# A change to a kernel

A Trainium2 kernel in raw Bass. Each change is traced through the code before it is run; then its result is given, and at the end why.

## The inputs

The reference program's inputs, by name, type and shape:

~~~text
L0_attn_a_x: float32 [2, 1024, 128]
L0_attn_a_time_maa_x: float32 [1, 1, 128]
L0_attn_a_time_maa_w: float32 [1, 1, 128]
L0_attn_a_time_maa_k: float32 [1, 1, 128]
L0_attn_a_time_maa_v: float32 [1, 1, 128]
L0_attn_a_time_maa_r: float32 [1, 1, 128]
L0_attn_a_maa_w1: float32 [128, 128]
L0_attn_a_maa_w2: float32 [4, 32, 128]
L0_attn_a_decay_w1: float32 [128, 64]
L0_attn_a_decay_w2: float32 [64, 128]
L0_attn_a_time_decay: float32 [1, 1, 128]
L0_attn_a_time_faaaa: float32 [1, 16, 1, 1, 8]
L0_attn_a_Wr: float32 [128, 128]
L0_attn_a_Wk: float32 [128, 128]
L0_attn_a_Wv: float32 [128, 128]
L0_attn_a_Wo: float32 [128, 128]
L0_attn_a_ln_g: float32 [128]
L0_attn_a_ln_b: float32 [128]
L0_attn_b_w_qkv: float32 [3072, 128]
L0_attn_b_w_out: float32 [128, 1024]
L0_attn_b_b_out: float32 [128]
L0_ffn_gate_w: float32 [128, 32]
L0_ffn_shared_gate_w: float32 [128, 256]
L0_ffn_shared_up_w: float32 [128, 256]
L0_ffn_shared_down_w: float32 [256, 128]
L0_ffn_routed_gate_w: float32 [32, 128, 256]
L0_ffn_routed_up_w: float32 [32, 128, 256]
L0_ffn_routed_down_w: float32 [32, 256, 128]
~~~

## The kernel

This version passes the check below. Parts that the changes do not touch are left out, as marked.

~~~python
from contextlib import ExitStack
from dataclasses import dataclass
import concourse.bass as bass
from concourse import mybir
F32 = mybir.dt.float32
BF16 = mybir.dt.bfloat16
I32 = mybir.dt.int32
U32 = mybir.dt.uint32
ALU = mybir.AluOpType
ACT = mybir.ActivationFunctionType
AX = mybir.AxisListType.X
P = 128
C = 128
BATCH = 2
SEQ = 1024
TOK = BATCH * SEQ
TILES = TOK // P
CHUNK = 512
CT = CHUNK // P
STEPS = TOK // CHUNK
HALVES = SEQ // CHUNK
EPS = 1e-5
ARENA = 23808
BACK_AT = ARENA - TOK
HEADS_A = 16
N_A = C // HEADS_A
DECAY = 64
MIX = 32
HEADS_B = 16
D_B = 64
PAIRS = HEADS_B * D_B // P
LEVELS = 5
QK = 3 * CHUNK
TILES_B = QK // P
EXPERTS = 32
INNER = 256
WROW = 2 * INNER + INNER // P * C
SLOT_ROWS = 32
# ... lines 39 to 44 stand in the diff
TABLE = EXPERTS * HALF_TILES
WARM_FIRST, WARM_BETWEEN = 2, 1
assert SLOTS >= TOK // SLOT_ROWS + EXPERTS - 1 and RUNS % 8 == 0
CONST = {}
_at = 0
for _n, _w in [("ident", P), ("half", TILES), ("head_ones", P), ("later", P), ("expert_rank", EXPERTS),
               ("tile_reset", EXPERTS * TILES), ("slot_no", SLOTS), ("tile_start", TILES),
               ("mask_causal", 32), ("mask_block", 32), ("pick", N_A * P)]:
    CONST[_n] = (_at, _w)
    _at += _w
CONST_COLS = _at
class Chain:
    def __init__(self, eng, sem):
        self.eng, self.sem, self.n, self.moving = eng, sem, 0, 0
    def __call__(self, ins):
        ins.then_inc(self.sem, 1)
        self.n += 1
        self.eng.wait_ge(self.sem, self.moving + self.n)
    def enter(self, i, per):
        self.moving, self.start, self.per = i * per, self.n, per
    def leave(self, times):
        assert self.n - self.start == self.per, (self.n - self.start, self.per)
        self.moving, self.n = 0, self.start + self.per * times
def hybrid_block(nc, w, out):
    with ExitStack() as ctx:
        def sb(name, shape, dt=F32):
            return ctx.enter_context(nc.sbuf_tensor(name, shape, dt))
        def sem(name):
            return ctx.enter_context(nc.semaphore(name))
        psum = ctx.enter_context(nc.psum_tensor("psum", [P, 8 * 512], F32))
        bank = [psum[:, i * 512:i * 512 + 512] for i in range(8)]
        experts = sb("experts", [P, EXPERTS * WROW])
        x_tok = sb("x_tok", [P, TOK])
        const = sb("const", [P, CONST["pick"][0]])
        vectors = sb("vectors", [P, 9])
        gate_w = sb("gate_w", [P, EXPERTS])
        shared_up = sb("shared_up", [P, 2 * INNER])
        shared_down = sb("shared_down", [P, INNER // P * C])
        zeros = sb("zeros", [P, C])
        place_col = sb("place_col", [P, 2])
        spare = sb("spare", [P, RUNS])
        exact_bf = sb("exact_bf", [P, 2 * P], BF16)
        ones_bf, later_bf = exact_bf[:, 0:P], exact_bf[:, P:2 * P]
        attend_bf = sb("attend_bf", [P, 2 * P], BF16)
        mask_bf, pair_bf = attend_bf[:, 0:P], attend_bf[:, P:2 * P]
        masks = sem("masks")
        stat = sb("stat", [P, 4 * CT])
        arena = sb("arena", [P, ARENA])
        used = [0]
        def carve(n):
            at = used[0]
            used[0] += n
            assert used[0] <= ARENA, used[0]
            return arena[:, at:at + n]
        def constant(name):
            at, width = CONST[name]
            return const[:, at:at + width]
        ident = constant("ident")
        (maa_x, maa_w, maa_k, maa_v, maa_r, t_decay, faaaa, ln_g, ln_b) = (vectors[:, i:i + 1] for i in range(9))
        sorted_x = [nc.dram_tensor(f"sorted_x{k}", (RUNS * P, ROW), F32, kind="Internal").ap() for k in range(2)]
        y_tok = nc.dram_tensor("y_tok", (TOK + RUNS * P, C), F32, kind="Internal").ap()
        loaded, loaded_later, loaded_turned = sem("loaded"), sem("loaded_later"), sem("loaded_turned")
        loaded_x, loaded_experts = [sem(f"loaded_x{c}") for c in range(STEPS)], sem("loaded_experts")
        loaded_weights = sem("loaded_weights")
        ids = sem("ids")
        zero_row, zeroed, stored = sem("zero_row"), sem("zeroed"), sem("stored")
        dve_chain, act_chain, pool_chain = sem("dve_chain"), sem("act_chain"), sem("pool_chain")
        ln_var, ln_rstd = sem("ln_var"), sem("ln_rstd")
        def tiles_of(ap):
            return ap.rearrange("p (a b) -> p a b", b=C)
        def over(col):
            return col.unsqueeze(2).to_broadcast([P, CT, C])
        mean, var, rstd = (stat[:, CT * i:CT * i + CT] for i in range(3))
        def norm_first(dve, chain, src, centred, square):
            chain(dve.reduce_sum(mean, src, AX))
            chain(dve.scalar_tensor_tensor(tiles_of(centred), over(mean), -1.0 / C, src, ALU.mult, ALU.add))
            chain(dve.tensor_tensor(square, centred, centred, ALU.mult))
            chain(dve.reduce_sum(var, tiles_of(square), AX))
            dve.tensor_scalar(var, var, 1.0 / C, EPS, ALU.mult, ALU.add).then_inc(ln_var, 1)
        def norm_last(dve, centred, target, n):
# ... lines 125 to 144 left out
        a_bn, a_stats = carve(CT * 6), [[carve(2 * CT) for _ in range(STEPS)] for _ in range(2)]
        a_rstd, a_shift = ([[carve(CT) for _ in range(STEPS)] for _ in range(2)] for _ in range(2))
        a_xn, a_yn = carve(CHUNK), carve(CHUNK)
        F_ROWS_AT, F_SMALL_AT = used[0], ARENA - 400
        a_x = [carve(CHUNK + 1) for _ in range(2)]
        a_xx, a_mix, a_th = carve(CHUNK), carve(CHUNK), carve(CHUNK)
        a_t = [carve(CHUNK) for _ in range(4)]
        F_ROWS_END = used[0]
        a_d = carve(CHUNK)
        a_k, a_v, a_r = ([carve(CHUNK) for _ in range(2)] for _ in range(3))
        TABLES_AT = used[0]
        a_kv = [carve(CHUNK) for _ in range(4)]
        TABLES_END = used[0]
        a_g = [carve(CHUNK) for _ in range(4)]
        a_state = carve(N_A * (CHUNK + 1)).rearrange("p (m t) -> p m t", m=N_A)
        a_ruk, a_diag, a_y, a_ynt = (carve(CHUNK) for _ in range(4))
        assert used[0] <= F_SMALL_AT, used[0]
        s = {n: sem("a_" + n) for n in (
            "heads weights mixers turned_v spread rows_in rows decay_in decay_mean decay_exp var rstd shift var_y rstd_y shift_y xn xt xs xx "
# ... lines 164 to 173 left out
        def a_pe(pe):
# ... lines 175 to 220 left out
            def spread_rows(c, q):
                if q == 0:
                    pe.wait_ge(s["rows"], 1)
# ... lines 224 to 229 left out
                for j in range(HALF):
                    if q == 0 and j == HALF - 1:
                        pe.wait_ge(s["mix"], min(c + 2, STEPS))
                    rows = slice(32 * j, 32 * j + 32)
                    i = pe.matmul(WIDE[j][:, :], a_rows[rows, q * P:q * P + P], a_v[c % 2][rows, :], start=True, stop=True)
# ... lines 235 to 272 left out
            def warm(columns, times=1):
                for _ in range(times):
# ... lines 275 to 299 left out
            def keep_busy(c, n):
                after(pe, s["y"], c)
                for _ in range(n):
                    pe.matmul(YB[:, :], ident, wrkvo, start=True, stop=True)
            def keep_busy_last(n):
                pe.wait_ge(s["kv"], N_A * STEPS)
                for _ in range(n):
# ... lines 307 to 370 left out
        def a_act(act):
# ... lines 372 to 457 left out
            def heads_and_rows():
# ... lines 459 to 461 left out
                act.activation(a_rows, DECAYS[:, 0:2 * P], ACT.Copy).then_inc(s["rows"], 1)
            def masks_in():
                act.wait_ge(loaded_later, LATER_LOADS * 16)
                act.wait_ge(masks, 1)
                for n, name in enumerate(("mask_causal", "mask_block")):
                    for j in range(4):
                        rows, at = slice(32 * j, 32 * j + 32), 64 * n + j % 2 * 32
                        act.activation(mask_bf[rows, at:at + 32], constant(name)[rows, :], ACT.Copy)
# ... lines 470 to 613 left out
        def a_dve(dve):
# ... lines 615 to 669 left out
            def own_rows():
# ... lines 671 to 675 left out
                chain(dve.tensor_scalar(spare[:, :], constant("slot_no")[:, 0:RUNS], float(P), float(TOK), ALU.mult, ALU.add))
# ... lines 677 to 743 left out
        f_gated = [carve(CHUNK) for _ in range(2)]
        f_h = [carve(CHUNK) for _ in range(2)]
        f_slot_col, f_slot_row = carve(1), carve(SLOTS)
# ... lines 747 to 766 left out
        f_picks = [carve(TABLE) for _ in range(2)] + [carve(HALF_TILES)]
# ... lines 768 to 773 left out
        f_slot_at, f_row = sb("slot_at", [P, SLOTS], I32), sb("row", [P, TILES], U32)
        f_to = sb("to", [P, RUNS], U32)
        f_gx = [carve(ROW) for _ in range(8)]
        f_gxt = [carve(P) for _ in range(2)]
        f_sg, f_sh = ([a[:, i * INNER:i * INNER + INNER] for i in range(2)] for a in f_gated)
        f_sht = [f_h[0][:, i * INNER:i * INNER + INNER] for i in range(2)]
        f_gy = [carve(C) for _ in range(4)]
        f_w = [carve(WROW) for _ in range(6)]
        f_w_act, f_w_dve = ([carve(WROW) for _ in range(5)] for _ in range(2))
        assert used[0] <= F_SMALL_AT, used[0]
        EARLY, EARLY_TILES, EARLY_AT = 2, 2 * CT, used[0] - WROW
# ... lines 785 to 795 left out
        f_bn, f_stats = carve(CT * 6), [carve(2 * CT) for _ in range(STEPS)]
        f_rstd, f_shift = ([carve(CT) for _ in range(STEPS)] for _ in range(2))
# ... lines 798 to 800 left out
        signals = ("ids shift xn xn_last xt xt_copied logits best scored scaled counts placed slot_col slot_row rows shared gated h y_shared down "
                   "gx_t gxt gu sg sh sh_t sht y y_copied to w_act w_dve").split()
        t = {n: sem("f_" + n) for n in signals}
        PER = {n: RUNS for n in signals}
        PER.update({n: STEPS for n in "shift xn xt xt_copied logits best scaled y_shared down".split()})
        PER.update(shift=STEPS - 1, xn=STEPS - 1)
        PER.update({n: 2 for n in "ids counts placed".split()})
        PER.update(scored=3)
        PER.update({n: 1 for n in "xn_last slot_col slot_row rows".split()})
        PER.update(shared=4 * STEPS, gated=2 * STEPS, h=2 * STEPS)
# ... lines 811 to 816 left out
        def rows_bank(k, c):
            if k == 0:
                return bank[(2, 1, 1, 0)[c]]
            return ring("rows", c, 0) if c < EARLY else bank[c % 2]
        def logits_bank(k, c, chunks=1):
            if k == 1 and c < EARLY:
                return ring("logits", c, 0)[:, 0:CT * EXPERTS]
            at = c % 2 * CT * EXPERTS if k == 1 else 0
            return (bank[0] if k == 1 else rows_bank(k, c))[:, at:at + chunks * CT * EXPERTS]
# ... lines 826 to 868 left out
        def route(dve, chain, k, c, chunks, between=lambda: None):
# ... lines 870 to 888 left out
            at = c % 2 * CT
            dve.tensor_tensor(one_hot_of(c // 2).rearrange("p (e i) -> p i e", e=EXPERTS)[:, at:at + chunks * CT, :],
# ... lines 891 to 906 left out
        def front_scale(pool, k, c):
            front_done(pool, k, "xt", c + 1)
            front_done(pool, k, "scored", 2 if c < EARLY else 3)
            rows = rows_of(k, c)
            pool.tensor_tensor(rows, rows, part_of(f_score, c).unsqueeze(2).to_broadcast([P, CT, C]), ALU.mult)\
# ... lines 912 to 955 left out
            before, a = half_of(k, 0), half_of(k, 1)
            front_done(dve, k, "counts", 2)
            start = by(a.counts)[:, :, 0]
            chain(dve.tensor_tensor(start, start, before.over, ALU.add))
            chain(dve.tensor_tensor_scan(a.upto, tile_reset, a.counts, 0.0, ALU.mult, ALU.add))
            whole_slots(dve, chain, a)
            chain(dve.tensor_tensor_scan(a.taken, a.slots, zeros[:, 0:EXPERTS], before.taken[:, EXPERTS - 1:EXPERTS],
                                         ALU.add, ALU.add))
            chain(dve.tensor_tensor(a.first, a.taken, a.slots, ALU.subtract))
            chain(dve.tensor_tensor(a.jump, a.first, before.taken, ALU.subtract))
            chain(dve.tensor_tensor(a.place, a.upto, a.rank, ALU.add))
            chain(dve.scalar_tensor_tensor(by(a.upto), by(a.place), 0.0, spread(a.jump), ALU.is_ge, ALU.mult))
            chain(dve.tensor_tensor(a.place, a.place, a.upto, ALU.add))
            chain(dve.tensor_tensor(by(a.place), by(a.place), spread(before.taken), ALU.add))
            row_numbers(dve, chain, a, 1)
            chain(dve.tensor_scalar(before.cmp[:, 0:EXPERTS], before.taken, place_col[:, 1:2], None, ALU.is_le))
            chain(dve.reduce_sum(before.cmp[:, EXPERTS:], before.cmp[:, 0:EXPERTS], AX))
            chain(dve.scalar_tensor_tensor(before.cmp[:, EXPERTS:], before.cmp[:, EXPERTS - 1:EXPERTS], -float(EXPERTS), before.cmp[:, EXPERTS:],
                                           ALU.mult, ALU.add))
            chain(dve.tensor_scalar(before.cmp[:, 0:EXPERTS], a.taken, place_col[:, 1:2], None, ALU.is_le))
            chain(dve.reduce_sum(f_slot_col, before.cmp, AX))
            dve.tensor_scalar(f_slot_col, f_slot_col, EXPERTS - 1.0, None, ALU.min).then_inc(t["slot_col"], 1)
        LATE = (1, 1)
        def shared_in(pe, k, c):
            front_done(pe, k, "h", 2 * c)
            for n in (0, 2, 1, 3):
                pe.matmul(bank[2 + n][:, :], shared_up[:, n * P:n * P + P], turned_rows(k, c),
                          start=True, stop=True).then_inc(t["shared"], 1)
        def shared_out(pe, k, c):
            front_done(pe, k, "h", 2 * c + 2)
            front_done(pe, k, "down", c)
            front_done(pe, k, "placed", 1)
            for i in range(CT):
                for half in range(2):
                    mm = pe.matmul(bank[6][:, i * C:i * C + C], f_h[half][:, i * P:i * P + P],
                                   shared_down[:, half * C:half * C + C], start=(half == 0), stop=(half == 1))
            mm.then_inc(t["y_shared"], 1)
        def gate_shared(act, k, c, n):
            front_done(act, k, "shared", 4 * c + 2 * n + 1)
            front_done(act, k, "h", 2 * (c - 1) + n + 1)
            act.activation(f_gated[n], bank[2 + n][:, :], ACT.Silu).then_inc(t["gated"], 1)
        def product_shared(dve, k, c):
            front_done(dve, k, "y_shared", c)
            for n in range(2):
                front_done(dve, k, "shared", 4 * c + 2 * n + 2)
                front_done(dve, k, "gated", 2 * c + n + 1)
                dve.tensor_tensor(f_h[n], f_gated[n], bank[4 + n][:, :], ALU.mult).then_inc(t["h"], 1)
        def add_shared(dve, k, c):
            chunk = x_tok[:, c * CHUNK:c * CHUNK + CHUNK]
            front_done(dve, k, "y_shared", c + 1)
            dve.tensor_tensor(chunk, chunk, bank[6][:, :], ALU.add).then_inc(t["down"], 1)
        def f_pe(pe, k):
            def done(eng, name, count):
                if count > 0:
                    eng.wait_ge(t[name], PER[name] * k + count)
            late = LATE[k]
            if k == 0:
                front_logits(pe, k, 2)
                for _ in range(4):
                    pe.matmul(rows_bank(k, 3)[:, :], ident, shared_up[:, :], start=True, stop=True)
                front_turn(pe, k, 3)
                front_logits(pe, k, 3)
                shared_out(pe, k, 0)
            else:
                front_turn(pe, k, 2)
                front_turn(pe, k, 3)
                front_logits(pe, k, 2)
                front_logits(pe, k, 3)
                shared_out(pe, k, 0)
            count_tokens(pe, k, 1)
            shared_in(pe, k, late)
            done(pe, "slot_col", 1)
            pe.matmul(bank[7][0:1, 0:P], f_slot_col, ident, start=True, stop=True).then_inc(t["slot_row"], 1)
            shared_out(pe, k, late)
            for c in range(late + 1, STEPS):
                shared_in(pe, k, c)
                shared_out(pe, k, c)
            done(pe, "placed", 2)
            done(pe, "down", STEPS)
            done(pe, "rows", 1)
# ... lines 1036 to 1042 stand in the diff
            def turn_in(s):
                pe.wait_ge(slot_in[s % 8], 16 * (RUNS // 8 * k + s // 8 + 1))
# ... lines 1045 to 1052 stand in the diff
                    mm = pe.matmul(bank[2 + s % 2][rows, :], f_gxt[s % 2][:, rows], weights, start=True, stop=True)
                mm.then_inc(t["gu"], 1)
            def turn_h(s):
                done(pe, "sh", s + 1)
                for half in range(2):
                    part = slice(half * P, half * P + P)
                    mm = pe.transpose(bank[4 + s % 2][:, part], f_sh[s % 2][:, part], ident)
# ... lines 1060 to 1066 stand in the diff
                        mm = pe.matmul(bank[6 + s % 2][SLOT_ROWS * j:SLOT_ROWS * j + SLOT_ROWS, 0:C], f_sht[s % 2][:, rows],
# ... lines 1068 to 1077 stand in the diff
                    down(s - 2)
                if 0 <= s - 1 < RUNS:
                    turn_h(s - 1)
        def f_act(act, k):
            def done(eng, name, count):
                if count > 0:
                    eng.wait_ge(t[name], PER[name] * k + count)
            if k == 0:
                front_copy(act, k, 3)
            else:
                gate_shared(act, k, 0, 0)
                front_norm(act, k, 2)
                gate_shared(act, k, 0, 1)
                front_copy(act, k, 2)
                front_copy(act, k, 3)
            front_score(act, k, 1)
            for c in range(LATE[k], STEPS):
                for n in range(2):
                    gate_shared(act, k, c, n)
            def copy_in(s):
                done(act, "gx_t", s + 1)
                done(act, "gu", s - 1)
                act.activation(f_gxt[s % 2], bank[s % 2][:, 0:P], ACT.Copy).then_inc(t["gxt"], 1)
            def gate(s):
                done(act, "gu", s + 1)
                done(act, "sh", s - 1)
                act.activation(f_sg[s % 2], bank[2 + s % 2][:, 0:INNER], ACT.Silu).then_inc(t["sg"], 1)
            def copy_y(s):
                done(act, "y", s + 1)
                after(act, returned[s % 4], 16 * (RUNS // 4 * k + s // 4))
# ... lines 1108 to 1114 stand in the diff
            for s in range(2):
                copy_weights(s)
            for s in range(-1, RUNS + 2):
                if s + 1 < RUNS:
                    copy_in(s + 1)
                if 0 <= s and s + 2 < RUNS:
                    copy_weights(s + 2)
                if 0 <= s < RUNS:
                    gate(s)
                if 0 <= s - 2:
                    copy_y(s - 2)
        def f_dve(dve, chain, k):
            def done(eng, name, count):
                if count > 0:
                    eng.wait_ge(t[name], PER[name] * k + count)
            if k == 0:
                front_statistics(dve, chain, 3)
                first_rows(dve, chain, k)
            else:
                row_ids(dve, k)
                first_rows(dve, chain, k)
            c = STEPS - 1
            dve.wait_ge(ln_rstd, LN_F[k] + STEPS)
            for i in range(CT):
                ins = dve.tensor_scalar(rows_of(k, c)[:, i], x_tok[:, c * CHUNK + i * C:c * CHUNK + i * C + C],
                                        f_stats[c][:, 2 * i:2 * i + 1], f_rstd[c][:, i:i + 1], ALU.subtract, ALU.mult)
            ins.then_inc(t["xn_last"], 1)
            if k == 1:
                product_shared(dve, k, 0)
                route(dve, chain, k, 2, 2)
            else:
                route(dve, chain, k, 2, 1)
                product_shared(dve, k, 0)
                route(dve, chain, k, 3, 1)
            late = LATE[k]
            add_shared(dve, k, late - 1)
            second_places(dve, chain, k)
# ... lines 1152 to 1158 stand in the diff
                    product_shared(dve, k, c + 1)
            def product(s):
                done(dve, "sg", s + 1)
                done(dve, "sh_t", s - 1)
                dve.tensor_tensor(f_sh[s % 2], f_sg[s % 2], bank[2 + s % 2][:, INNER:2 * INNER], ALU.mult)\
                   .then_inc(t["sh"], 1)
            def copy_h(s):
                done(dve, "sh_t", s + 1)
                done(dve, "y", s - 1)
# ... lines 1168 to 1186 stand in the diff
            part = slice(c * CHUNK, c * CHUNK + CHUNK)
            return dve.tensor_tensor(x_tok[:, part], x_tok[:, part], f_back[:, part], ALU.add)
        def scatter(pool, k, tiles):
            last = tiles[-1] // HALF_TILES
            front_done(pool, k, "scaled", 2 * last + 2)
            front_done(pool, k, "ids", last + 1)
            front_done(pool, k, "placed", last + 1)
            pool.wait_ge(zeroed, 64)
            for i in tiles:
                pool.indirect_dma_start(out=sorted_x[k], out_offset=bass.IndirectOffsetOnAxis(ap=f_row[:, i:i + 1], axis=0),
                                        in_=row_of(k, i), in_offset=None).then_inc(scattered, 16)
        def f_pool(pool, k):
            def done(eng, name, count):
                if count > 0:
                    eng.wait_ge(t[name], PER[name] * k + count)
            if k == 0:
                front_scale(pool, k, 0)
                front_scale(pool, k, 1)
                front_power(pool, k, 3)
                scatter(pool, k, range(0, HALF_TILES))
            else:
                front_power(pool, k, 2)
                front_power(pool, k, 3)
                scatter(pool, k, range(0, HALF_TILES))
            front_scale(pool, k, 2)
            front_scale(pool, k, 3)
            scatter(pool, k, range(HALF_TILES, TILES))
            def address(s):
                pool.wait_ge(slot_in[s % 8], 16 * (RUNS // 8 * k + s // 8 + 1))
                pool.tensor_copy(f_to[:, s:s + 1], f_gx[s % 8][:, C:ROW]).then_inc(t["to"], 1)
            for s in range(2):
                address(s)
            for s in range(RUNS):
                if s + 2 < RUNS:
                    address(s + 2)
                done(pool, "to", s + 1)
                done(pool, "y_copied", s + 1)
                pool.indirect_dma_start(out=y_tok, out_offset=bass.IndirectOffsetOnAxis(ap=f_to[:, s:s + 1], axis=0),
                                        in_=f_gy[s % 4], in_offset=None).then_inc(returned[s % 4], 16)
        def f_sp(sp, k):
            def done(eng, name, count):
                if count > 0:
# ... lines 1229 to 1235 stand in the diff
                done(sp, "to", s - 7)
                sp.dma_start(f_gx[s % 8], sorted_x[k][s * P:s * P + P, :]).then_inc(slot_in[s % 8], 16)
            done(sp, "rows", 1)
            for s in range(6):
                if s % 2 == 0:
                    done(sp, "down", s // 2)
                weights(s)
            sp.wait_ge(scattered, 16 * TILES * (k + 1))
            for s in range(8):
                fetch(s)
            for s in range(6, RUNS):
                if s + 2 < RUNS:
                    fetch(s + 2)
                weights(s)
            for j in range(4):
                sp.wait_ge(returned[j], 16 * (RUNS // 4) * (k + 1))
            for c in range(STEPS):
                sp.dma_start(tiles_of(f_back[:, c * CHUNK:c * CHUNK + CHUNK]),
                             y_tok[c * CHUNK:c * CHUNK + CHUNK].rearrange("(i p) c -> p i c", p=P)).then_inc(gathered[c], 16)
        used[0] = 0
        b_x = carve(TOK)
        b_odd, b_even = carve(TOK // 2), carve(TOK // 2)
        b_q, b_k = carve(QK), carve(QK)
        b_v = [carve(TILES_B * P).rearrange("p (i d) -> p i d", d=P) for _ in range(2)]
        b_s = carve(QK)
        b_max = carve(2 * TILES_B)
        b_e = [carve(QK) for _ in range(2)]
        b_y, b_zt, b_rec, b_yn = carve(SEQ), carve(SEQ), carve(SEQ), carve(SEQ)
        b_rz = carve(SEQ // 32)
        b_w, b_wo = [carve(3 * P) for _ in range(2)], [carve(C) for _ in range(2)]
        b_bias = carve(C)
        b_ones = carve(D_B)
        b_bn, b_stats = carve(CT * 6), [carve(2 * CT) for _ in range(STEPS)]
        b_rstd, b_shift = ([carve(CT) for _ in range(STEPS)] for _ in range(2))
        assert used[0] <= EARLY_AT, (used[0], EARLY_AT)
        b_low = arena[:, used[0]:EARLY_AT]
        b_picks = [b_low[:, TABLE:TABLE + CT * EXPERTS], b_low[:, TABLE + CT * EXPERTS:2 * TABLE], b_low[:, 2 * TABLE:2 * TABLE + CT]]
        f_half_early = Half(place=b_low[:, TABLE:2 * TABLE], counts=b_low[:, 0:TABLE], rank=b_low[:, TABLE:2 * TABLE],
                            **f_early_half)
        b_norm = [b_y[:, 0:CHUNK], b_y[:, CHUNK:SEQ]] + [carve(CHUNK) for _ in range(2)]
        assert used[0] <= BACK_AT, used[0]
        b_warm = carve(1)
        coarse_of = [[b_rec[:, 0:SEQ // 2], b_yn], [carve(SEQ // 2), carve(SEQ // 2)]]
        assert used[0] <= F_SMALL_AT, used[0]
        b_pool = [[], []]
        for b in range(BATCH):
            at = 0
            for level in range(1, LEVELS + 1):
                width = SEQ // 2 ** level
                b_pool[b].append(coarse_of[b][0] if level == 1 else coarse_of[b][1][:, at:at + width])
                at += 0 if level == 1 else width
        h = {n: sem("b_" + n) for n in (
            "shift xn xt x pooled packed packed_odd ready coarse proj drained scored subbed turned expd weighed merged summed y_out z_out divided normed o biased "
            "acc logits_in").split()}
        w_in, wo_in, bias_in = [sem(f"b_w_in{r}") for r in range(2)], [sem(f"b_wo_in{r}") for r in range(2)], sem("b_bias_in")
        UNITS = BATCH * PAIRS
        IN, IN_Y = 8, (2, 3)
        MERGES = LEVELS
        LAST = UNITS - 1
        AMONG = {PAIRS + 3: [("rows", 0, 0)], PAIRS + 4: [("rows", 1, 0), ("logits", 0, 0)], PAIRS + 5: [("logits", 1, 0)],
                 PAIRS + 6: [("place", 0, 0)]}
        filled = []
        for n in range(-1, UNITS + 1):
            if n + 1 < UNITS:
                filled += [("in", n + 1, j) for j in range(IN) if j not in IN_Y]
            filled += AMONG.get(n, [])
            if n in (2, 3):
                filled += [("turn", n, 0)]
            if 1 <= n < UNITS:
                filled += [("out", n - 1, j) for j in range(2)]
        turn_of = {f: i for i, f in enumerate(filled)}
        def ring(kind, n, j):
            if kind == "out" and n == LAST:
                n = LAST - 1
            if kind == "in" and j in IN_Y:
                return Y[j - IN_Y[0]]
            return bank[turn_of[kind, n, j] % 2]
        S, Y, Z = bank[2:4], bank[4:6], bank[6:8]
        def turned_in(c):
            return Z[c] if c < 2 else ring("turn", c, 0)
# ... lines 1316 to 1368 left out
        def b_pe(pe):
# ... lines 1370 to 1376 left out
            def keep_busy(times):
                for _ in range(times):
                    pe.matmul(Y[0], ident, const[:, 0:CHUNK], start=True, stop=True)
            def bank_free(kind, n, j):
# ... lines 1381 to 1385 left out
                if before >= 0:
# ... lines 1387 to 1391 left out
                    elif kind == "rows":
# ... lines 1393 to 1407 left out
            def project_last(n):
                at = n // PAIRS * CHUNK + 3 * P
                bank_free("in", n, 4)
                for which, x in enumerate((b_odd, b_even)):
                    mm = pe.matmul(ring("in", n, 4)[:, which * P:which * P + P], b_w[n % 2][:, which * P:which * P + P],
                                   x[:, at:at + P], start=True, stop=True)
                mm.then_inc(h["proj"], 1)
            def values(n):
# ... lines 1416 to 1425 left out
            def scores(n, part):
# ... lines 1427 to 1432 left out
                for head in range(2):
                    rows = slice(head * D_B, head * D_B + D_B)
                    mask = mask_bf[rows, rough * 64:rough * 64 + 64].unsqueeze(1).to_broadcast([D_B, count, 64])
                    pe.matmul(S[head][:, 0:64 * count], pair_bf[rows, :], mask, start=True, stop=False)
                for i in range(part.start, part.stop):
                    for r in range(2):
                        for head in range(2):
                            rows = slice(head * D_B, head * D_B + D_B)
                            at = (i - part.start) * 64
                            mm = pe.matmul(S[head][64 * r:64 * r + 64, at:at + 64], qk_block(b_q, i, r)[rows],
                                           qk_block(b_k, i, r)[rows], start=False, stop=(i == part.stop - 1))
                mm.then_inc(h["scored"], 1)
            def sum_weights(n, part):
                e = chunk_of(b_e[n % 2], part)
                after(pe, h["z_out"], n)
                for i in range(part.start, part.stop):
                    for head in range(2):
                        for r in range(2):
                            rows, out = slice(64 * r, 64 * r + 64), slice(64 * head, 64 * head + 64)
                            for cols, place in places(r, i):
                                mm = pe.matmul(place(Z[r][out]), b_ones[rows], e[rows, head, i - part.start, cols],
# ... lines 1454 to 1456 left out
            def weighted(n, part):
# ... lines 1458 to 1465 left out
                for i in range(part.start, part.stop):
                    for head in range(2):
                        for r in range(2):
                            rows, out = slice(64 * r, 64 * r + 64), slice(64 * head, 64 * head + 64)
                            for cols, place in places(r, i):
                                mm = pe.matmul(place(Y[r][out]), b_v[n % 2][rows, i, out], e[rows, head, i - part.start, cols],
                                               start=(i == 0), stop=last_place(r, i, cols))
                mm.then_inc(h["weighed"], 1)
            def add_weights(n):
                pe.wait_ge(h["merged"], MERGES * n + MERGES)
                after(pe, h["z_out"], n)
                for head in range(2):
                    for r in range(2):
                        rows, out = slice(64 * r, 64 * r + 64), slice(64 * head, 64 * head + 64)
                        mm = pe.matmul(Z[r][out], b_ones[rows], b_e[n % 2][rows, head * CHUNK:head * CHUNK + CHUNK],
# ... lines 1481 to 1507 left out
            values(0)
            for n in range(UNITS + 1):
# ... lines 1510 to 1525 left out
                if new:
                    values(n + 1)
                for kind, c, j in AMONG.get(n, []):
                    bank_free(kind, c, j)
                    if kind == "rows":
# ... lines 1531 to 1554 left out
        def b_act(act):
# ... lines 1556 to 1617 left out
            for n in range(UNITS + 1):
# ... lines 1619 to 1633 left out
                for kind, c, j in AMONG.get(n, []):
                    if kind == "rows":
# ... lines 1636 to 1648 left out
        def b_dve(dve, chain):
# ... lines 1650 to 1705 left out
            def gather_out(n, j):
                dve.wait_ge(h["biased"], n // PAIRS + 1)
                dve.wait_ge(h["o"], 2 * n + j + 1)
                at = n // PAIRS * SEQ + j * CHUNK
                part = slice(at, at + CHUNK)
# ... lines 1711 to 1856 left out
        def b_sp(sp):
            def weights_in(n):
                sp.dma_start(b_w[n % 2].rearrange("p (n c) -> p n c", c=P), w["w_qkv"][n % PAIRS])\
                  .then_inc(w_in[n % 2], 16)
            def out_weights_in(n):
                sp.dma_start(b_wo[n % 2], w["w_out"][n % PAIRS]).then_inc(wo_in[n % 2], 16)
            sp.dma_start(b_bias, w["b_out"].to_broadcast([P, C])).then_inc(bias_in, 16)
# ... lines 1864 to 1866 left out
            for n in range(2, UNITS + 1):
                if n < UNITS:
                    sp.wait_ge(h["proj"], IN * (n - 2) + IN)
                    weights_in(n)
                if n >= 3:
                    sp.wait_ge(h["o"], 2 * (n - 3) + 2)
# ... lines 1873 to 1883 left out
        for m in range(N_A):
            rows = slice(32 * (m % 4) + 16 * (m // 4), 32 * (m % 4) + 16 * (m // 4) + HEADS_A)
            turned_loads.append((wo_turned[rows, :], w["wrkvo"][:, 3 * C:4 * C].rearrange("(h m) c -> m h c", m=N_A)[m]))
            turned_loads.append((ln_turned[rows, :], w["vectors"][:, 7:9].rearrange("(h m) c -> m h c", m=N_A)[m]))
# ... lines 1888 to 1891 left out
        def _(sp):
            def x_in(c):
                sp.dma_start(tiles_of(x_tok[:, c * CHUNK:c * CHUNK + CHUNK]),
                             w["x"][c * CT:c * CT + CT].rearrange("i p c -> p i c")).then_inc(loaded_x[c], 16)
            x_in(0)
            for dst, src in loads:
                sp.dma_start(dst, src).then_inc(loaded, 16)
            for dst, src in weight_loads:
                sp.dma_start(dst, src).then_inc(loaded_weights, 16)
            for c in range(1, STEPS):
                x_in(c)
            for dst, src in later:
                sp.dma_start(dst, src).then_inc(loaded_later, 16)
            for dst, src in turned_loads:
                sp.dma_start(dst, src).then_inc(loaded_turned, 16)
            for i in range(EXPERT_LOADS):
                part = slice(i * EXPERTS * WROW // EXPERT_LOADS, (i + 1) * EXPERTS * WROW // EXPERT_LOADS)
                sp.dma_start(experts[:, part], w["experts"][:, part]).then_inc(loaded_experts, 16)
            sp.wait_ge(zero_row, 1)
            sp.wait_ge(ids, 2)
            for k in range(2):
                empty = sorted_x[k].rearrange("(s p) c -> p s c", p=P)
                sp.dma_start(empty[:, :, 0:C], zeros[:, :].unsqueeze(1).to_broadcast([P, RUNS, C])).then_inc(zeroed, 16)
                sp.wait_ge(zeroed, 32 * k + 16)
                sp.dma_start(empty[:, :, C], spare[:, :], allow_slow_non_contiguous=True).then_inc(zeroed, 16)
            f_sp(sp, 0)
            b_sp(sp)
            f_sp(sp, 1)
            for c in range(STEPS):
                sp.wait_ge(final, c + 1)
                sp.dma_start(out[c * CT:c * CT + CT].rearrange("i p c -> p i c"),
                             tiles_of(x_tok[:, c * CHUNK:c * CHUNK + CHUNK])).then_inc(stored, 16)
            sp.wait_ge(stored, 16 * STEPS)
        @block.tensor
        def _(pe):
# ... lines 1927 to 1931 left out
        def _(act):
# ... lines 1933 to 1937 left out
        def _(pool):
# ... lines 1939 to 1945 left out
        def _(dve):
# ... lines 1947 to 1952 left out
def _constants():
    import numpy as np
    c = np.zeros((P, CONST_COLS), np.float32)
    def put(name, value):
        at, width = CONST[name]
        c[:, at:at + width] = np.broadcast_to(value, (P, width))
# ... lines 1959 to 1975 left out
def kernel(**inputs):
# ... lines 1977 to 1982 left out
    laid = {
# ... lines 1984 to 2002 left out
        ], 2).reshape(P, EXPERTS * WROW),
# ... lines 2004 to 2014 left out
~~~

## The check

Each version is built for the chip and then run in the instruction-level simulator with its race detector on. The run must end, and the outputs must be finite and agree with the reference within bounds. A version can fail by a data race, a semaphore race, a deadlock, NaN or inf, wrong values, a read of memory that it has not written, or a refusal by the build. The simulator fills memory that was never written with NaN and refuses most reads of bytes that still belong to an earlier tile.

## Change 1, to the kernel above

~~~diff
--- before.py
+++ after.py
@@ -39,6 +39,7 @@
 SLOTS = 96
 SIDE = P // SLOT_ROWS
 RUNS = SLOTS * SLOT_ROWS // P
+FOUND = 2
 ROW = C + 1
 ROUNDER = 1.5 * 2.0 ** 28
 HALF_TILES = TILES // 2
@@ -1036,7 +1037,9 @@
             pe.wait_ge(loaded_experts, 16 * EXPERT_LOADS)
             expert_at = {}
             def find(s):
-                expert_at[s] = pe.value_load(f_slot_at[0:1, SIDE * s:SIDE * s + 1], min_val=0, max_val=(EXPERTS - 1) * WROW)
+                _, values = nc.values_load_multi_w_load_instructions(
+                    f_slot_at[0:1, s:s + FOUND], [pe.engine], min_val=0, max_val=(EXPERTS - 1) * WROW)
+                expert_at.update(zip(range(s, s + FOUND), values))
             def side_weights(s, at, n):
                 return (experts[:, bass.ds(expert_at[s] + at, n)], f_w_act[s % 5][:, at:at + n],
                         f_w_dve[s % 5][:, at:at + n], f_w[s % 6][:, at:at + n])
@@ -1045,8 +1048,10 @@
                 pe.transpose(bank[s % 2][:, 0:P], f_gx[s % 8][:, 0:C], ident).then_inc(t["gx_t"], 1)
             def gate_up(s):
                 done(pe, "gxt", s + 1)
-                done(pe, "w_act", s + 1)
-                done(pe, "w_dve", s + 1)
+                if s < 2:
+                    done(pe, "w_act", s + 1)
+                if s < 3:
+                    done(pe, "w_dve", s + 1)
                 pe.wait_ge(w_slot[s % 6], 16 * (RUNS // 6 * k + s // 6 + 1))
                 for j, weights in enumerate(side_weights(s, 0, 2 * INNER)):
                     rows = slice(SLOT_ROWS * j, SLOT_ROWS * j + SLOT_ROWS)
@@ -1060,7 +1065,6 @@
                 mm.then_inc(t["sh_t"], 1)
             def down(s):
                 done(pe, "sht", s + 1)
-                done(pe, "y_copied", s - 1)
                 for half in range(2):
                     for j, weights in enumerate(side_weights(s, 2 * INNER + half * C, C)):
                         rows = slice(half * P + SLOT_ROWS * j, half * P + SLOT_ROWS * j + SLOT_ROWS)
@@ -1068,10 +1072,10 @@
                                        weights, start=(half == 0), stop=(half == 1))
                 mm.then_inc(t["y"], 1)
             for s in range(-1, RUNS + 2):
-                if 0 <= s < RUNS:
-                    find(s)
                 if s + 1 < RUNS:
                     turn_in(s + 1)
+                if 0 <= s < RUNS and s % FOUND == 0:
+                    find(s)
                 if 0 <= s < RUNS:
                     gate_up(s)
                 if 0 <= s - 2:
@@ -1108,7 +1112,7 @@
                 act.activation(f_gy[s % 4], bank[6 + s % 2][:, 0:C], ACT.Copy).then_inc(t["y_copied"], 1)
             def copy_weights(s):
                 done(act, "y", s - 4)
-                at = act.value_load(f_slot_at[0:1, SIDE * s + 1:SIDE * s + 2], min_val=0, max_val=(EXPERTS - 1) * WROW)
+                at = act.value_load(f_slot_at[0:1, 1 * RUNS + s:1 * RUNS + s + 1], min_val=0, max_val=(EXPERTS - 1) * WROW)
                 act.activation(f_w_act[s % 5], experts[:, bass.ds(at, WROW)], ACT.Copy).then_inc(t["w_act"], 1)
             done(act, "rows", 1)
             act.wait_ge(loaded_experts, 16 * EXPERT_LOADS)
@@ -1152,7 +1156,7 @@
             product_shared(dve, k, late)
             done(dve, "slot_row", 1)
             chain(dve.tensor_scalar(f_slot_row[0:1, :], bank[7][0:1, 0:SLOTS], float(WROW), None, ALU.mult))
-            dve.tensor_copy(f_slot_at[0:1, :], f_slot_row[0:1, :]).then_inc(t["rows"], 1)
+            dve.tensor_copy(f_slot_at[0:1, :].rearrange("o (j s) -> o s j", j=SIDE), f_slot_row[0:1, :].rearrange("o (s j) -> o s j", j=SIDE)).then_inc(t["rows"], 1)
             for c in range(late, STEPS):
                 add_shared(dve, k, c)
                 if c + 1 < STEPS:
@@ -1168,19 +1172,19 @@
                 dve.tensor_copy(f_sht[s % 2], bank[4 + s % 2][:, 0:INNER]).then_inc(t["sht"], 1)
             def copy_weights(s):
                 done(dve, "y", s - 4)
-                at = dve.value_load(f_slot_at[0:1, SIDE * s + 2:SIDE * s + 3], min_val=0, max_val=(EXPERTS - 1) * WROW)
+                at = dve.value_load(f_slot_at[0:1, 2 * RUNS + s:2 * RUNS + s + 1], min_val=0, max_val=(EXPERTS - 1) * WROW)
                 dve.tensor_copy(f_w_dve[s % 5], experts[:, bass.ds(at, WROW)]).then_inc(t["w_dve"], 1)
             done(dve, "rows", 1)
             dve.wait_ge(loaded_experts, 16 * EXPERT_LOADS)
-            for s in range(2):
+            for s in range(3):
                 copy_weights(s)
             for s in range(0, RUNS + 1):
                 if s >= 1:
                     copy_h(s - 1)
                 if s < RUNS:
                     product(s)
-                if s + 2 < RUNS:
-                    copy_weights(s + 2)
+                if s + 3 < RUNS:
+                    copy_weights(s + 3)
             done(dve, "down", STEPS)
         def add_experts(dve, k, c):
             dve.wait_ge(gathered[c], 16 * (k + 1))
@@ -1229,7 +1233,7 @@
                     eng.wait_ge(t[name], PER[name] * k + count)
             def weights(s):
                 done(sp, "y", s - 5)
-                at = sp.value_load(f_slot_at[0:1, SIDE * s + 3:SIDE * s + 4], min_val=0, max_val=(EXPERTS - 1) * WROW)
+                at = sp.value_load(f_slot_at[0:1, 3 * RUNS + s:3 * RUNS + s + 1], min_val=0, max_val=(EXPERTS - 1) * WROW)
                 sp.dma_start(f_w[s % 6], w["experts"][:, bass.ds(at, WROW)]).then_inc(w_slot[s % 6], 16)
             def fetch(s):
                 done(sp, "gx_t", s - 7)
~~~

### Trace

1. Hunks in order.
- `FOUND = 2` is a new constant.
- `find` loads two PE offsets at once from `f_slot_at[0:1, s:s + FOUND]`.
- `gate_up` waits on `w_act` only for s < 2 and on `w_dve` only for s < 3.
- `down` loses its wait on `y_copied`; it writes bank[6 + s % 2].
- The PE loop puts `find` after `turn_in` and runs it on even s.
- ACT, DVE and SP read `f_slot_at` at `j * RUNS + s`.
- The copy into `f_slot_at` is permuted.
- DVE copies its weights three runs ahead instead of two, over the five buffers of `f_w_dve`.

2. Layout of `f_slot_at`. SLOTS is 96, SLOT_ROWS 32, SIDE 4 and RUNS 24. The source view `"o (s j) -> o s j"` has shape 1x24x4, and so does the destination view of `"o (j s)"`. Slot 4s+j therefore lands at 24j+s. PE reads s (j=0), ACT 24+s, DVE 48+s and SP 72+s. For s=23, SP reads 95, the last column. Both operands lie in SBUF on partition 0, and the last destination step is 24 elements within one row, which is legal. All 96 columns are written before `rows` rises, and each reader has `done(..., "rows", 1)` in front. This closes.

3. `find`. On s=0 it fills keys 0 and 1, on s=2 keys 2 and 3, and on s=22 keys 22 and 23; the read ends at column 24, inside j=0. `gate_up(1)` uses key 1 from trip 0. `down(21)` on trip 23 uses key 21 from trip 20. Every key exists before its use. The helper's body is not printed; its result is unpacked as two values for one engine, and nothing printed contradicts that.

4. Does anything still order `f_w_act[s % 5]` before `gate_up(s)` for s >= 2? ACT trip s runs `copy_in(s + 1)`, `copy_weights(s + 2)`, `gate(s)`, `copy_y(s - 2)`. Weights 2 are copied in trip 0 and `copy_in(2)` follows in trip 1. PE waits `gxt` >= 3 for `gate_up(2)`, which `copy_in(2)` raises. Middle: weights 12 in trip 10, `copy_in(12)` in trip 11. Last: weights 23 in trip 21, `copy_in(23)` in trip 22. The Trainium skill gives ScalarE a strict FIFO, and the increment fires on completion, so `done(pe, "gxt", s + 1)` covers these writes.

5. `f_w_dve`. Weights 0, 1 and 2 keep the direct wait. Weights 3 are copied in DVE trip 0 after `product(0)`. Before `gate_up(3)`, PE has run `turn_h(1)`, which waits `sh` >= 2, raised by `product(1)` in DVE trip 1. That is later in DVE order than `copy_weights(3)`. For s=23 the copy is in trip 20, and `turn_h(21)` waits for `product(21)` in trip 21. The RAW side closes.

6. Reuse and deadlock for the deeper DVE prefetch. `copy_weights(s + 3)` waits `y` >= s-1, so `down(s - 2)` is finished. Buffer (s+3)%5 last held run s-2, so this is exactly the right wait. Can that `y` arrive? `down(s - 2)` comes after `gate_up(s)` on PE and needs `sht` s-1, from `copy_h(s - 2)` in DVE trip s-1. At s=5: `copy_weights(8)` wants y=4, and `down(3)` needs `copy_h(3)` from DVE trip 4. PE then needs nothing from DVE past trip 5's `product(5)`. No cycle.

7. Buffer `f_w_dve[2]` is now written before `product(0)`. `EARLY_AT = used[0] - WROW` starts at `f_w_dve[4]`, so buffer 2 lies below the early rows. Weights 4 are still written after `product(1)`, behind `slot_in` and SP's wait on `scattered`. Part of the carving is left out, so aliases of buffer 2 cannot be fully checked. No fault shown.

8. The removed wait `done(pe, "y_copied", s - 1)` kept `down(s)` from overwriting bank[6 + s % 2] before `copy_y(s - 2)` had read it. What replaces it? `copy_y(s - 2)` sits at the end of ACT trip s. `down(s)` runs in PE trip s+2, normally behind `gate_up(s + 2)`, which waits `gxt` s+3, raised by `copy_in(s + 2)` in ACT trip s+1. That is after `copy_y(s - 2)`. For s=2: `gate_up(4)` waits for `copy_in(4)` in trip 3, and `copy_y(0)` was in trip 2. For s=21: `gate_up(23)` waits for `copy_in(23)` in trip 22, and `copy_y(19)` was in trip 21. Both are ordered.

9. The tail differs, because `gate_up` stops at 23. `down(22)` runs in PE trip 24 with no `gate_up(24)` before it and writes bank 6, which `copy_y(20)` reads at the end of ACT trip 22. The waits behind PE at that point:
- `gxt` 24, from `copy_in(23)`, is the first thing in ACT trip 22, before `copy_y(20)`.
- `turn_h(22)` waits `sh` 23, from `product(22)`, which needs `sg` 23 from `gate(22)`; that too precedes `copy_y(20)` in trip 22.
- `done(pe, "sht", s + 1)` needs `copy_h(22)`, which opens DVE trip 23 before `product(23)` and waits only on `sh_t` 23 and `y` 21.

No path contains `gate(23)` or a later ACT instruction. `turn_h(23)` comes after `down(22)` in PE trip 24. SP's `w_slot` and Pool's `returned` bring nothing past `copy_y(20)` to PE either.

10. `down(23)` on bank 7 is similar. `turn_h(23)` gives `sh` 24, hence `gate(23)`, which orders `copy_y(20)` but not `copy_y(21)`, placed after `gate(23)` in ACT trip 23. `copy_y(21)` reads bank 7. In addition, `copy_y` may be held by its `returned` wait while PE advances. The Trainium skill says TensorE writing a bank and quadrant that ScalarE reads at once raises a collision, so a semaphore is needed.

11. Weighing: layout, pair loading and both weight waits hold. The `y_copied` removal holds through s=21 and fails for 22 and 23 in each k, because the implied order came from `gate_up(s + 2)`. The first pair met is `down(22)` against `copy_y(20)` on bank 6 at k=0. In practice the read may finish first, so values might be right, but a detector that works on ordering should report it. The forecast is a data race in PSUM.

Verdict before the run: it fails with a data race (chance of passing: 14 in 100).

### Result

The version failed with a data race.

~~~text
PsumBankConflict: PSUM bank conflict (core 0): PE WRITE(psum) and the earlier Activation READ(psum) both use PSUM bank 6, partitions 0-31, and nothing orders them: the earlier instruction is Activation instruction #222 and engine PE is only synchronized with Activation instructions through #221.
Prior Instruction I-7276 : ACT Activation wait:S[f_returned0]>=80 out=[dt.float32@arena_set+8819:[[23808, 128], [1, 128]]] in=[dt.float32@psum_set+3072:[[4096, 128], [1, 128]], 0, 1, 0] func=ActivationFunctionType.Copy  update:S[f_y_copied]++1
Current Instruction I-2472 :  PE Matmult out=[dt.float32@psum_set+3072:[[4096, 32], [1, 128]]] in=[dt.float32@experts_set:R[PE_tmp_2470][[24576, 128], [1, 128]], dt.float32@arena_set+1024:[[23808, 128], [1, 32]]] start_tensor_calc=True stop_tensor_calc=False tile_size=(128, 32) tile_position=(0, 0) 
~~~

## Trying a fix

Step 9 found this. Activation #222, with `f_returned0` >= 80, is `copy_y(20)` at k=0, reading bank 6; PE's write is `down(22)`. Synchronization through #221 stops just short. Step 10's `down(23)` against `copy_y(21)` has the same gap; both need `y_copied`.

~~~diff
--- before.py
+++ after.py
@@ -1066,4 +1066,6 @@
             def down(s):
                 done(pe, "sht", s + 1)
+                if s >= RUNS - 2:
+                    done(pe, "y_copied", s - 1)
                 for half in range(2):
                     for j, weights in enumerate(side_weights(s, 2 * INNER + half * C, C)):
~~~

Counts 21 and 22 are raised by `copy_y(20)` and `copy_y(21)`, so both tail writes follow their reads. The original waited for the same counts, and neither copy needs the `down` that waits for it, so no cycle appears. Earlier runs keep the order through `gxt`. The remaining risk is k=1, which the stopped run never reached, where `f_w_dve[2]` is written before `product(0)` over arena columns that may have other readers. Chance of passing: 87 in 100.

The patched version passed the check.

The run confirms the order for both tail writes in each k. On the risk named in the forecast, `f_w_dve[2]` written before `product(0)` at k=1, the checker raised nothing; part of the carving and of the waits is left out, so the printed code alone does not settle it. The patch cures the fault, though it was not run on a chip. It restores the dropped wait for two runs of 24 in each k, and the rest of the change stands.

## Why change 1 failed

The rule that decides the case comes from the Trainium skill's page on PSUM: accesses by two engines to one bank and quadrant need an order. The page reports errors, wrong reads or dropped writes when they overlap, so a run on a chip could end with an error or wrong values. If the `returned` wait delays the copy, the write can also replace the values before they are read.

Before the change, the unconditional `done(pe, "y_copied", s - 1)` in `down` gave that order.

The trace in hindsight. Step 9 decided it: it followed `gxt`, `sh` and `sht` and found nothing beyond `gate(22)`, which is the reported pair. The second pair, in step 10, follows by the same reasoning; the run stopped before it could report that pair, and the condition of the patched version covers it. Step 3 rested on the unprinted load helper and step 7 on left-out carving. The patched version keeps the helper with two values and the three-ahead `f_w_dve` copies, so the check objects to neither; that shows nothing about a chip.

To carry over. When a wait is removed because a later stage's wait implies it in a software pipeline, check the last trips, where that stage no longer runs, and name the furthest instruction of the other engine still known to be complete.
